# A change to a kernel

A Trainium2 kernel in raw Bass. Each change is traced through the code before it is run; then its result is given, and at the end why.

## The inputs

From the reference program:

~~~python
kernel_name = 'mk_macaron_d1_jaxref_r8_30e8dd'
_drawn_inputs = setup_inputs
def setup_inputs(seed: int=0):
    np.random.seed(seed)
    _w = jnp.asarray
    def _L0_attn_setup():
        import jax, jax.numpy as jnp
        import numpy as np
        B, T, D = (4, 256, 128)
        NUM_HEADS, HEAD_DIM = (16, 64)
        ROPE_THETA = 10000.0
        def precompute_freqs_cis(dim, max_seq_len, theta=10000.0):
            inv_freq = 1.0 / theta ** (jnp.arange(0, dim, 2, dtype=jnp.float32) / dim)
            freqs = jnp.outer(jnp.arange(max_seq_len, dtype=jnp.float32), inv_freq)
            return (jnp.cos(freqs), jnp.sin(freqs))
        def apply_rotary_emb(x, cos, sin):
            c = cos[None, None, :, :]
            s = sin[None, None, :, :]
            x1, x2 = jnp.split(x.astype(jnp.float32), 2, axis=-1)
            return jnp.concatenate([x1 * c - x2 * s, x1 * s + x2 * c], axis=-1).astype(x.dtype)
        key = jax.random.key(seed)
        ks = jax.random.split(key, 5)
        scale = 1.0 / np.sqrt(D)
        return {'x': jax.random.normal(ks[0], (B, T, D), dtype=jnp.float32), 'wq': jax.random.normal(ks[1], (NUM_HEADS * HEAD_DIM, D), dtype=jnp.float32) * scale, 'wk': jax.random.normal(ks[2], (NUM_HEADS * HEAD_DIM, D), dtype=jnp.float32) * scale, 'wv': jax.random.normal(ks[3], (NUM_HEADS * HEAD_DIM, D), dtype=jnp.float32) * scale, 'wo': jax.random.normal(ks[4], (D, NUM_HEADS * HEAD_DIM), dtype=jnp.float32) * scale}
    _L0_attn_in = _L0_attn_setup()
    def _L0_ffn_setup():
        import jax, jax.numpy as jnp
        import numpy as np
        DIM = 128
        HIDDEN = 384
        SCALE = 1.0 / 127.0
        def _dequant(w_int, dtype):
            return w_int.astype(dtype) * jnp.asarray(SCALE, dtype)
        key = jax.random.key(seed)
        k_x, k_g, k_u, k_d = jax.random.split(key, 4)
        x = jax.random.normal(k_x, (4, 256, DIM), dtype=jnp.float32)
        w_gate = jax.random.randint(k_g, (HIDDEN, DIM), -127, 128, dtype=jnp.int32)
        w_up = jax.random.randint(k_u, (HIDDEN, DIM), -127, 128, dtype=jnp.int32)
        w_down = jax.random.randint(k_d, (DIM, HIDDEN), -127, 128, dtype=jnp.int32)
        return {'x': x, 'w_gate': w_gate, 'w_up': w_up, 'w_down': w_down}
    _L0_ffn_in = _L0_ffn_setup()
    _d = {'L0_attn_x': _L0_attn_in['x'], 'L0_attn_wq': _L0_attn_in['wq'], 'L0_attn_wk': _L0_attn_in['wk'], 'L0_attn_wv': _L0_attn_in['wv'], 'L0_attn_wo': _L0_attn_in['wo'], 'L0_ffn_w_gate': _L0_ffn_in['w_gate'], 'L0_ffn_w_up': _L0_ffn_in['w_up'], 'L0_ffn_w_down': _L0_ffn_in['w_down']}
    _x0 = _d['L0_attn_x']
    _d['L0_attn_x'] = jax.random.normal(jax.random.fold_in(jax.random.key(seed), 1), (4, 1024, 128), dtype=_x0.dtype)
    del _x0
    return _d
def setup_inputs(seed=0):
    import zlib
    import numpy as np
    out = dict(_drawn_inputs(seed))
    spreads = {}
    factors = {'L0_attn_wq': 8.0, 'L0_attn_wk': 8.0, 'L0_attn_wv': 8.0, 'L0_attn_wo': 8.0}
    for name, (base, spread) in spreads.items():
        noise = np.random.default_rng([zlib.crc32(name.encode()), seed]).standard_normal(out[name].shape)
        drawn = base * np.exp(spread * noise) if base else spread * noise
        out[name] = jnp.asarray(drawn.astype(out[name].dtype))
    for name, factor in factors.items():
        out[name] = (out[name] * factor).astype(out[name].dtype)
    return out
~~~

## The kernel

This version passes the check below. Parts that the changes do not touch are left out, as marked.

~~~python
import concourse.bass as bass
from concourse import mybir
from contextlib import ExitStack
F32 = mybir.dt.float32
F32R = mybir.dt.float32r
BF16 = mybir.dt.bfloat16
INT32 = mybir.dt.int32
ACT = mybir.ActivationFunctionType
ALU = mybir.AluOpType
AX = mybir.AxisListType
BATCH, SEQ, DIM = 4, 1024, 128
HEADS, HEAD_DIM, HIDDEN = 16, 64, 384
TOKENS = BATCH * SEQ
ROPE_THETA = 10000.0
EPS = 1e-5
DEQUANT = 1.0 / 127.0
SCORE_SCALE = HEAD_DIM ** -0.5
P = 128
CHUNK = 512
N_CHUNKS = TOKENS // CHUNK
FF_TILES = HIDDEN // P
PAIRS = HEADS // 2
ALL_PAIRS = BATCH * PAIRS
BLOCKS = SEQ // P
HALF = HEAD_DIM // 2
MASKED = -1e30
EXP_AND_LN = "natural_log_exp_and_others"
def some(count):
    return not isinstance(count, int) or count > 0
def settle(engine):
    engine.nop(nofuse=True)
def for_each(engine, count, body):
    body(0)
    if count > 1:
        with engine.Fori(1, count) as i:
            body(i)
def macaron_half(nc, tag, x, x_arrived, x_rest_arrived, weights, mean_of, eps_col, mem_a, mem_b, banks, xn_out, x_out, stored, prefetch):
    (gate_high, gate_low), (up_high, up_low), w_down = weights
    with ExitStack() as ctx:
        def sem(name):
            return ctx.enter_context(nc.semaphore(f"{tag}_{name}"))
        def sb(name, shape, dt=F32):
            return ctx.enter_context(nc.sbuf_tensor(f"{tag}_{name}", shape, dt))
# ... lines 44 to 59 left out
        K = FF_TILES
        PAIRS_OF_CHUNKS = N_CHUNKS // 2
        def cols(c):
            return bass.ds(c * CHUNK, CHUNK)
        def all_chunks(engine, chunk):
            for u in range(2):
# ... lines 66 to 71 left out
        with nc.Block() as block:
            @block.tensor
            def _(pe):
# ... lines 75 to 92 left out
                def product(out, high, low, u, k):
                    w = slice(k * P, (k + 1) * P)
                    nc.tensor.matmul(out, high[:, w], xn_high[u][:], start=True, stop=False)
                    nc.tensor.matmul(out, high[:, w], xn_low[u][:], start=False, stop=False)
                    return nc.tensor.matmul(out, low[:, w], xn_high[u][:], start=False, stop=True)
                def chunk(i, u, first, last):
                    c = 2 * i + u
                    def gate_up(k):
                        n, m = K * c + k, K * u + k
                        if k == 0:
                            pe.wait_ge(low_done, c + 1)
                        if not (first and m < 2):
                            pe.wait_ge(silu_done, n - 1)
                        product(gate[m % 2][:], gate_high, gate_low, u, k).then_inc(gate_full, 1)
                        if not (first and m < 2):
                            pe.wait_ge(hidden_done, n - 1)
                        product(up[m % 2][:], up_high, up_low, u, k).then_inc(up_full, 1)
                    def down_of(k):
                        n, m = K * c + k, K * u + k
                        pe.wait_ge(hidden_done, n + 1)
                        if k == 0 and not (first and u == 0):
                            pe.wait_ge(x_done, c)
                        nc.tensor.matmul(down[:], w_down[:, k, :], hidden[m % 2], start=(k == 0),
                                         stop=(k == K - 1)).then_inc(down_done, 1)
                    gate_up(0)
                    if not last:
                        if first and u == 0 and x_rest_arrived is not None:
                            pe.wait_ge(x_rest_arrived, 16)
                        if norm_b and not first:
                            pe.wait_ge(centred_b_done, c - 1)
                        mean_a(c + 2)
                    gate_up(1)
                    down_of(0)
                    if norm_b and not first:
                        variance_b(c - 2)
                    gate_up(2)
                    if not last:
                        variance_a(c + 2)
                    down_of(1)
                    if norm_b and not (first and u == 0):
                        mean_b(c - 1, N_CHUNKS if last else c + 3)
                    down_of(2)
                if x_arrived is not None:
# ... lines 136 to 145 left out
            def _(act):
                def square_of_a(c):
                    act.wait_ge(centred_a_done, c + 1)
                    if some(c):
                        act.wait_ge(var_a_full, c)
                    nc.scalar.activation(square_a, centred_a, ACT.Square).then_inc(square_a_done, 1)
                def rstd_of_a(c):
                    act.wait_ge(var_a_full, c + 1)
                    if some(c):
                        act.wait_ge(xn_a_done, c)
                    nc.scalar.activation(rstd_a[:], var_a[:], ACT.Ln, bias=eps_col[:, 0:1]).then_inc(ln_a_done, 1)
                    act.wait_ge(ln_a_done, c + 1)
                    nc.scalar.activation(rstd_a[:], rstd_a[:], ACT.Exp, scale=-0.5).then_inc(rstd_a_done, 1)
                def square_of_b(c, u):
                    act.wait_ge(centred_b_done, c + 1)
                    if some(c):
                        act.wait_ge(var_b_full, c)
                    nc.scalar.activation(square_b, centred_b[u], ACT.Square).then_inc(square_b_done, 1)
                def rstd_of_b(c):
                    act.wait_ge(var_b_full, c + 1)
                    if some(c):
                        act.wait_ge(xn_b_done, c)
                    nc.scalar.activation(rstd_b[:], var_b[:], ACT.Ln, bias=eps_col[:, 0:1]).then_inc(ln_b_done, 1)
                    act.wait_ge(ln_b_done, c + 1)
                    nc.scalar.activation(rstd_b[:], rstd_b[:], ACT.Exp, scale=-0.5).then_inc(rstd_b_done, 1)
                def chunk(i, u, first, last):
                    c = 2 * i + u
                    def silu_of(k):
                        n, m = K * c + k, K * u + k
                        act.wait_ge(gate_full, n + 1)
                        if not (first and m < 2):
                            act.wait_ge(hidden_done, n - 1)
                        nc.scalar.activation(silu[m % 2], gate[m % 2][:], ACT.Silu).then_inc(silu_done, 1)
                    silu_of(0)
                    if not last:
                        square_of_a(c + 2)
                    silu_of(1)
                    silu_of(2)
                    if norm_b or not last:
                        act.preload_act_table_set(EXP_AND_LN)
                    if not last:
                        rstd_of_a(c + 2)
                    if norm_b and not first:
                        rstd_of_b(c - 2)
                    if norm_b and not (first and u == 0):
                        square_of_b(c - 1, 1 - u)
                act.preload_act_table_set(EXP_AND_LN)
                for c in range(2):
                    square_of_a(c)
                    rstd_of_a(c)
                all_chunks(act, chunk)
                if norm_b:
                    act.preload_act_table_set(EXP_AND_LN)
                    rstd_of_b(N_CHUNKS - 2)
                    square_of_b(N_CHUNKS - 1, 1)
                    rstd_of_b(N_CHUNKS - 1)
            @block.vector
            def _(dve):
                def centre_a(c):
                    dve.wait_ge(mean_a_full, c + 1)
                    if some(c):
                        dve.wait_ge(xn_a_done, c)
                    nc.vector.tensor_tensor(centred_a, x[:, cols(c)], mean[:], ALU.subtract).then_inc(centred_a_done, 1)
                def normalise_a(c, u, first):
                    dve.wait_ge(rstd_a_done, c + 1)
                    if some(c):
                        dve.wait_ge(low_done, c)
                    nc.vector.tensor_tensor(xn_a, centred_a, rstd_a[:], ALU.mult).then_inc(xn_a_done, 1)
                    dve.wait_ge(xn_a_done, c + 1)
                    if not first:
                        dve.wait_ge(up_full, K * (c - 1))
                    nc.vector.tensor_copy(xn_high[u][:], xn_a).then_inc(high_done, 1)
                    dve.wait_ge(high_done, c + 1)
                    nc.vector.tensor_tensor(xn_low[u][:], xn_a, xn_high[u][:].bitcast(F32), ALU.subtract).then_inc(low_done, 1)
                def centre_b(c, u):
                    dve.wait_ge(mean_b_full, c + 1)
                    if some(c - 1):
                        dve.wait_ge(xn_b_done, c - 1)
                    nc.vector.tensor_tensor(centred_b[u], x[:, cols(c)], mean[:], ALU.subtract).then_inc(centred_b_done, 1)
                def chunk(i, u, first, last):
                    c = 2 * i + u
                    def hidden_of(k):
                        n, m = K * c + k, K * u + k
                        dve.wait_ge(silu_done, n + 1)
                        dve.wait_ge(up_full, n + 1)
                        if not (first and m < 2):
                            dve.wait_ge(down_done, n - 1)
                        nc.vector.tensor_tensor(hidden[m % 2], silu[m % 2], up[m % 2][:], ALU.mult).then_inc(hidden_done, 1)
                    hidden_of(0)
                    if not last:
                        centre_a(c + 2)
                    hidden_of(1)
                    hidden_of(2)
                    if norm_b and not (first and u == 0):
                        centre_b(c - 1, 1 - u)
                    dve.wait_ge(down_done, K * (c + 1))
                    nc.vector.scalar_tensor_tensor(out=x[:, cols(c)], in0=down[:], scalar=0.5, in1=x[:, cols(c)],
                                                   op0=ALU.mult, op1=ALU.add).then_inc(x_done, 1)
                    if not last:
                        normalise_a(c + 2, u, False)
                if x_arrived is not None:
                    dve.wait_ge(x_arrived, 16)
                for c in range(2):
                    centre_a(c)
                    normalise_a(c, c, True)
                all_chunks(dve, chunk)
                if norm_b:
                    dve.wait_ge(x_done, N_CHUNKS)
                    centre_b(N_CHUNKS - 1, 1)
            if norm_b:
                @block.gpsimd
                def _(pool):
                    def body(i):
                        for u in range(2):
                            c = 2 * i + u
                            if some(i):
                                pool.wait_ge(stored[u], 16 * i)
                            pool.wait_ge(rstd_b_done, c + 1)
                            nc.gpsimd.tensor_tensor(xn_b[u], centred_b[u], rstd_b[:], ALU.mult).then_inc(xn_b_done, 1)
                    for_each(pool, PAIRS_OF_CHUNKS, body)
            @block.sync
            def _(sp):
                def body(i):
                    for u in range(2):
                        c = 2 * i + u
                        if norm_b:
                            sp.wait_ge(xn_b_done, c + 1)
                            sp.dma_start(xn_out[:, cols(c)], xn_b[u]).then_inc(stored[u], 16)
                        else:
                            sp.wait_ge(x_done, c + 1)
                            sp.dma_start(x_out[:, cols(c)], x[:, cols(c)]).then_inc(stored[u], 16)
                body(0)
                if prefetch is not None:
                    xn_cur, w_cur, w_pairs, loaded = prefetch
                    for u in range(2):
                        sp.wait_ge(stored[u], 16)
                    sp.dma_start(xn_cur[:, 0, :], xn_out[:, 0:SEQ]).then_inc(loaded[0], 16)
                    sp.dma_start(w_cur[:, 0, :], w_pairs[0]).then_inc(loaded[0], 16)
                with sp.Fori(1, PAIRS_OF_CHUNKS) as i:
                    body(i)
                if x_out is not None:
                    for u in range(2):
                        sp.wait_ge(stored[u], 16 * PAIRS_OF_CHUNKS)
def attention(nc, x, xn_dram, xn_stored, w_pairs, wo_pairs, xn_cur, w_cur, loaded, cos, sin, tables_arrived, constants,
# ... lines 290 to 292 left out
    with ctx:
        def sb(name, shape, dt=F32):
            return ctx.enter_context(nc.sbuf_tensor(name, shape, dt))
        def sem(name):
            return ctx.enter_context(nc.semaphore(name))
# ... lines 298 to 304 left out
        v_cur = sb("v_cur", [P, 2, BLOCKS, P])
        swapped = sb("swapped", [P, CHUNK])
        t_cos = sb("t_cos", [P, CHUNK])
        t_sin = sb("t_sin", [P, CHUNK])
        rotated = sb("rotated", [P, CHUNK])
        max_scratch = sb("max_scratch", [P, CHUNK])
        max_left = sb("max_left", [P, 2 * BLOCKS])
        max_all = sb("max_all", [P, 2 * BLOCKS])
        neg_max_rows = sb("neg_max_rows", [2 * BLOCKS, P], F32R)
        psum_p = [[sb(f"psum_p{c}{h}", [P, CHUNK]) for h in range(2)] for c in range(2)]
        ln_sum = sb("ln_sum", [P, CHUNK])
        inv_sum = sb("inv_sum", [P, 2, CHUNK])
        head_out = sb("head_out", [P, 2, CHUNK])
        probs = probs_mem[:].rearrange("p (s h c) -> p s h c", s=4, h=2)
        scores, out_bank = banks[0:2], banks[2:4]
        max_bank, proj_bank, norm_bank = banks[4:6], banks[6], banks[7]
        ahead_banks = banks[0:4]
        swapped_of, rotated_of = (swapped, inv_sum[:, 0, :]), (rotated, inv_sum[:, 1, :])
        t_cos_of, t_sin_of = (t_cos, head_out[:, 0, :]), (t_sin, head_out[:, 1, :])
        ones_done = sem("ones_done")
        wo_loaded = [sem(f"wo_loaded{u}") for u in range(2)]
        filled = [sem(f"filled{u}") for u in range(2)]
        v_copied = [sem(f"v_copied{u}") for u in range(2)]
        proj_full, proj_free = sem("proj_full"), sem("proj_free")
        swap_done, rope_done, add_done = sem("swap_done"), sem("rope_done"), sem("add_done")
        high_done, split_done = sem("high_done"), sem("split_done")
        max_full, max_free = sem("max_full"), sem("max_free")
        max_ready = sem("max_ready")
        scores_full, probs_done = sem("scores_full"), sem("probs_done")
        out_step, sum_step = sem("out_step"), sem("sum_step")
        norm_full, norm_free = sem("norm_full"), sem("norm_free")
        ln_sum_done, inv_done, head_done = sem("ln_sum_done"), sem("inv_done"), sem("head_done")
        STEPS = [(0, j) for j in (0, 1, 3, 2)] + [(1, j) for j in (0, 1, 7, 2, 6, 3, 5, 4)]
        LAST = [3, 11]
        NS = len(STEPS)
        DIAG = [s for s, (c, j) in enumerate(STEPS) if j >= 4 * c]
        SUMS = [s for s, (c, j) in enumerate(STEPS) if (c, j) != (1, 0)]
        MAX_TILES = [(h, i, c) for h in range(2) for i in range(BLOCKS) for c in range(i // 4 + 1)]
        NT = len(MAX_TILES) + 1
        TILES_OF_STEP = [3,3,3,3,3,3,3,3,0,0,0,0]
        FIRST_TILE = [sum(TILES_OF_STEP[:s]) for s in range(len(STEPS))]
        LAG = 2
        SLOTS = 4
        N_FILL = 16 * 14
        def first_col(s):
            c, j = STEPS[s]
            return max(0, P * (j - 4 * c))
        def proj_unit(p2, u, n):
            return 12 * p2 + 8 * u + n + 1
        def v_unit(quad, n):
            return 12 * quad + 4 + n + 1
        def sums_through(p, s):
            return len(SUMS) * p + len([t for t in SUMS if t <= s])
        def sums_before(p, s, back):
            return sums_through(p, s - back) if s >= back else sums_through(p - 1, s - back + NS)
        PROJ_AT = {1: 0, 3: 1, 5: 2, 7: 3}
        ROPE_AT = {s + 1: n for s, n in PROJ_AT.items()}
        SPLIT_AT = {s + 2: n for s, n in PROJ_AT.items()}
        ROWS_AT = 9
        V_AT = {(0, 9): 0, (0, 10): 1, (0, 11): 2, (1, 0): 3}
        block = ctx.enter_context(nc.Block())
        @block.tensor
        def _(pe):
            def project(p2, u, n, ahead=False):
                t, c = divmod(n, 2)
                if n == 0:
                    pe.wait_ge(loaded[u], 32 * (p2 + 1))
                freed = proj_unit(p2, u, 0 if ahead else n) - 1
                if some(freed):
                    pe.wait_ge(proj_free, freed)
                nc.tensor.matmul((ahead_banks[n] if ahead else proj_bank)[:], w_cur[:, u, t * P:(t + 1) * P], xn_cur[:, u, c * CHUNK:(c + 1) * CHUNK],
                                 start=True, stop=True).then_inc(proj_full, 1)
            def project_v(quad, n):
                if some(v_unit(quad, n) - 1):
                    pe.wait_ge(proj_free, v_unit(quad, n) - 1)
                for b in range(2):
                    last = nc.tensor.matmul(proj_bank[:, 256 * b:256 * (b + 1)],
                                            xn_cur[:, 0, (2 * n + b) * P:(2 * n + b + 1) * P], w_cur[:, 0, 256:512],
                                            start=True, stop=True)
                last.then_inc(proj_full, 1)
            def max_tile(p, u, k):
                h, i, c = MAX_TILES[k]
                w = CHUNK if c < i // 4 else P * (i % 4 + 1)
                if some(NT * p + k - 1 + (k == 0)):
                    pe.wait_ge(max_free, NT * p + k - 1 + (k == 0))
                rows = slice(HEAD_DIM * h, HEAD_DIM * (h + 1))
                nc.tensor.matmul(max_bank[k % 2][:, 0:w], high[u][0][rows, i * P:(i + 1) * P],
                                 high[u][1][rows, c * CHUNK:c * CHUNK + w], start=True, stop=True).then_inc(max_full, 1)
            def max_to_rows(p):
                pe.wait_ge(max_ready, p + 1)
                pe.wait_ge(max_free, NT * p + NT - 2)
                nc.tensor.matmul(max_bank[0][0:2 * BLOCKS, 0:P], max_all[:], ident[:], start=True, stop=True).then_inc(max_full, 1)
            def score(p, u, s, h):
                c, j = STEPS[s]
                x0 = first_col(s)
                q = slice(c * CHUNK + x0, (c + 1) * CHUNK)
                if some(2 * NS * p + 2 * s + h - 1):
                    pe.wait_ge(probs_done, 2 * NS * p + 2 * s + h - 1)
                nc.tensor.matmul(scores[h][:, x0:], k_hh[u][h][:, j * P:(j + 1) * P], q_hl[u][h][:, q], start=True, stop=False)
                if s in DIAG:
                    nc.tensor.matmul(scores[h][:, x0:x0 + P], ident16[:], mask16[:], start=False, stop=False)
                nc.tensor.matmul(scores[h][:, x0:], k_l1[u][h][:, j * P:(j + 1) * P], q_hm[u][h][:, q], start=False,
                                 stop=True).then_inc(scores_full, 1)
            def times_v(p, u, s):
                c, j = STEPS[s]
                x0 = first_col(s)
                if j == 0:
                    if some(2 * (p - 1) + c + 1):
                        pe.wait_ge(head_done, 2 * (p - 1) + c + 1)
                pe.wait_ge(probs_done, 2 * NS * p + 2 * s + 2)
                for h in range(2):
                    last = nc.tensor.matmul(out_bank[c][HEAD_DIM * h:HEAD_DIM * (h + 1), x0:],
                                            v_cur[:, u, j, HEAD_DIM * h:HEAD_DIM * (h + 1)], probs[:, s % SLOTS, h, x0:],
                                            start=(j == 0), stop=(s == LAST[c]))
                last.then_inc(out_step, 1)
            def sum_probs(p, c):
                pe.wait_ge(sum_step, sums_through(p, LAST[c]))
                if some(4 * p + 2 * c):
                    pe.wait_ge(norm_free, 4 * p + 2 * c)
                for h in range(2):
                    last = nc.tensor.matmul(norm_bank[HEAD_DIM * h:HEAD_DIM * (h + 1), :], ones64[:], psum_p[c][h][:],
                                            start=True, stop=True)
                last.then_inc(norm_full, 1)
            def project_out(p, i, u, c):
                if c == 0:
                    pe.wait_ge(wo_loaded[u], 16 * (i + 1))
                pe.wait_ge(head_done, 2 * p + c + 1)
                pe.wait_ge(norm_free, 4 * p + 2 * c + 1)
                nc.tensor.matmul(norm_bank[:], wo_cur[:, u, :], head_out[:, c, :], start=True, stop=True).then_inc(norm_full, 1)
            def pair(i, u, first, last):
                p = 2 * i + u
                has_prev, has_next, has_next2 = not (first and u == 0), not (last and u == 1), not last
                for s in range(NS):
                    if s == 0:
                        if first:
                            pe.wait_ge(ones_done, 4)
                        pe.wait_ge(filled[u], N_FILL * (i + 1))
                        pe.wait_ge(v_copied[u], 16 * (i + 1))
                    if s == 0 and has_next:
                        pe.wait_ge(split_done, 4 * (p + 2))
                    tiles = [FIRST_TILE[s] + k for k in range(TILES_OF_STEP[s]) if has_next]
                    for h in range(2):
                        score(p, u, s, h)
                        if tiles:
                            max_tile(p + 1, 1 - u, tiles.pop(0))
                    if s >= LAG:
                        times_v(p, u, s - LAG)
                    elif has_prev:
                        times_v(p - 1, 1 - u, s - LAG + NS)
                    for k in tiles:
                        max_tile(p + 1, 1 - u, k)
                    if s in PROJ_AT and has_next2:
                        project(i + 1, u, PROJ_AT[s])
                    if s == 2 and has_prev:
                        sum_probs(p - 1, 1)
                    if s == 4 and has_prev:
                        project_out(p - 1, i - 1 + u, 1 - u, 1)
                    if s == 6:
                        sum_probs(p, 0)
                    if s == 8:
                        project_out(p, i, u, 0)
                    if (u, s) in V_AT and has_next2:
                        project_v(i + 1, V_AT[u, s])
                    if s == ROWS_AT and has_next:
                        max_to_rows(p + 1)
            for n in range(4):
                project(0, 0, n, ahead=True)
            pe.wait_ge(split_done, 4)
            for k in range(NT - 1):
                max_tile(0, 0, k)
                if k % 3 == 1 and k < 12:
                    project_v(0, k // 3)
                elif k % 3 == 1:
                    project(0, 1, k // 3 - 4, ahead=True)
            max_to_rows(0)
            for u in range(2):
                pair(0, u, True, False)
            with pe.Fori(1, ALL_PAIRS // 2 - 1) as i:
                for u in range(2):
                    pair(i, u, False, False)
            for u in range(2):
                pair(ALL_PAIRS // 2 - 1, u, False, True)
            for s in range(NS - LAG, NS):
                times_v(ALL_PAIRS - 1, 1, s)
            sum_probs(ALL_PAIRS - 1, 1)
            project_out(ALL_PAIRS - 1, ALL_PAIRS // 2 - 1, 1, 1)
        @block.scalar
        def _(act):
            def swap(p2, u, n, ahead=False):
                act.wait_ge(proj_full, proj_unit(p2, u, n))
                used = 4 * (2 * p2 + u) + n - ahead
                if some(used):
                    act.wait_ge(rope_done, used)
                bank = ahead_banks[n] if ahead else proj_bank
                for g in range(4):
                    src = slice(HALF * (g ^ 1), HALF * (g ^ 1) + HALF)
                    last = nc.scalar.activation(swapped_of[ahead and n % 2][HALF * g:HALF * (g + 1), :], bank[src, :], ACT.Copy)
                last.then_inc(swap_done, 1)
            def keep_v(quad, n, copied0, copied1):
                act.wait_ge(proj_full, v_unit(quad, n))
                if n == 0:
                    if some(copied0):
                        act.wait_ge(v_copied[0], copied0)
                    if some(copied1):
                        act.wait_ge(v_copied[1], copied1)
                nc.scalar.activation(v_stage[:, 2 * n:2 * n + 2, :], proj_bank[:].rearrange("p (b d) -> p b d", b=2),
                                     ACT.Copy).then_inc(proj_free, 1)
            def exponentials(p, s, h):
                x0 = first_col(s)
                act.wait_ge(scores_full, 2 * NS * p + 2 * s + h + 1)
                if h == 0:
                    if some(NS * p + s - SLOTS + 1):
                        act.wait_ge(out_step, NS * p + s - SLOTS + 1)
                    if some(sums_before(p, s, SLOTS - 1)):
                        act.wait_ge(sum_step, sums_before(p, s, SLOTS - 1))
                nc.scalar.activation(probs[:, s % SLOTS, h, x0:], scores[h][:, x0:], ACT.Exp,
                                     scale=SCORE_SCALE).then_inc(probs_done, 1)
            def invert(p, c):
                act.wait_ge(norm_full, 4 * p + 2 * c + 1)
                if some(2 * p + c):
                    act.wait_ge(inv_done, 2 * p + c)
                nc.scalar.activation(ln_sum[:], norm_bank[:], ACT.Ln).then_inc(norm_free, 1)
                act.wait_ge(norm_free, 4 * p + 2 * c + 1)
                if some(2 * (p - 1) + c + 1):
                    act.wait_ge(head_done, 2 * (p - 1) + c + 1)
                nc.scalar.activation(inv_sum[:, c, :], ln_sum[:], ACT.Exp, scale=-1.0).then_inc(inv_done, 1)
            def pair(i, u, first, last):
                p = 2 * i + u
                has_prev, has_next2 = not (first and u == 0), not last
                for s in range(NS):
                    for h in range(2):
                        exponentials(p, s, h)
                    if s in PROJ_AT and has_next2:
                        swap(i + 1, u, PROJ_AT[s])
                    if s == 2 and has_prev:
                        invert(p - 1, 1)
                    if s == 6:
                        invert(p, 0)
                    if (u, s) in V_AT and has_next2:
                        keep_v(i + 1, V_AT[u, s], 16 * (i + 1), 16 * (i + 1))
            act.preload_act_table_set(EXP_AND_LN)
            for n in range(4):
                swap(0, 0, n, ahead=True)
            for n in range(4):
                keep_v(0, n, 0, 0)
            for n in range(4):
                swap(0, 1, n, ahead=True)
            for u in range(2):
                pair(0, u, True, False)
            with act.Fori(1, ALL_PAIRS // 2 - 1) as i:
                for u in range(2):
                    pair(i, u, False, False)
            for u in range(2):
                pair(ALL_PAIRS // 2 - 1, u, False, True)
            invert(ALL_PAIRS - 1, 1)
        @block.vector
        def _(dve):
            def rope_cos(p2, u, n, ahead=False):
                c, b = n % 2, ahead and n % 2
                m = 4 * (2 * p2 + u) + n
                dve.wait_ge(swap_done, m + 1)
                if some(m - ahead):
                    dve.wait_ge(add_done, m - ahead)
                bank = ahead_banks[n] if ahead else proj_bank
                nc.vector.tensor_tensor(t_cos_of[b][:], bank[:], cos[:, c * CHUNK:(c + 1) * CHUNK], ALU.mult).then_inc(proj_free, 1)
            def rope_sin(p2, u, n, ahead=False):
                c, b = n % 2, ahead and n % 2
                nc.vector.tensor_tensor(t_sin_of[b][:], swapped_of[b][:], sin[:, c * CHUNK:(c + 1) * CHUNK],
                                        ALU.mult).then_inc(rope_done, 1)
            def split_high(p2, u, n, ahead=False):
                t, c = divmod(n, 2)
                m = 4 * (2 * p2 + u) + n
                cols = slice(c * CHUNK, (c + 1) * CHUNK)
                if n == 0:
                    if some(N_FILL * p2):
                        dve.wait_ge(filled[u], N_FILL * p2)
                dve.wait_ge(add_done, m + 1)
                nc.vector.tensor_copy(high[u][t][:, cols], rotated_of[ahead and n % 2][:]).then_inc(high_done, 1)
            def split_low(p2, u, n, ahead=False):
                t, c = divmod(n, 2)
                m = 4 * (2 * p2 + u) + n
                cols = slice(c * CHUNK, (c + 1) * CHUNK)
                dve.wait_ge(high_done, m + 1)
                nc.vector.tensor_tensor(low[u][t][:, cols], rotated_of[ahead and n % 2][:],
                                        high[u][t][:, cols].bitcast(F32), ALU.subtract).then_inc(split_done, 1)
            def max_of(p, k):
                h, i, c = MAX_TILES[k]
                dve.wait_ge(max_full, NT * p + k + 1)
                col = slice(BLOCKS * h + i, BLOCKS * h + i + 1)
                if c < i // 4:
                    nc.vector.reduce_max(max_left[:, col], max_bank[k % 2][:], AX.X).then_inc(max_free, 1)
                else:
                    w = P * (i % 4 + 1)
                    if k:
# ... lines 599 to 603 left out
            def join_max(p):
                dve.wait_ge(max_free, NT * p + NT - 1)
                both = max_all[:].rearrange("p (h i) -> p h i", h=2)[:, :, 4:]
                left = max_left[:].rearrange("p (h i) -> p h i", h=2)[:, :, 4:]
                nc.vector.tensor_tensor(both, both, left, ALU.max).then_inc(max_ready, 1)
            def negate_rows(p, i, u):
                dve.wait_ge(max_full, NT * p + NT)
                if some(N_FILL * (i + u)):
                    dve.wait_ge(filled[1 - u], N_FILL * (i + u))
                nc.vector.tensor_scalar(neg_max_rows[:], max_bank[0][0:2 * BLOCKS, 0:P], -1.0, None,
                                        ALU.mult).then_inc(max_free, 1)
            def normalise(p, c):
                dve.wait_ge(inv_done, 2 * p + c + 1)
                dve.wait_ge(out_step, NS * p + LAST[c] + 1)
                if some(4 * (p - 1) + 2 * c + 2):
                    dve.wait_ge(norm_full, 4 * (p - 1) + 2 * c + 2)
                nc.vector.tensor_tensor(head_out[:, c, :], out_bank[c][:], inv_sum[:, c, :], ALU.mult).then_inc(head_done, 1)
            def add_to_x(p, batch, c):
                dve.wait_ge(norm_full, 4 * p + 2 * c + 2)
                cols = bass.ds(batch * SEQ + c * CHUNK, CHUNK)
                nc.vector.tensor_tensor(x[:, cols], norm_bank[:], x[:, cols], ALU.add).then_inc(norm_free, 1)
            def pair(i, u, first, last):
                p = 2 * i + u
                has_prev, has_next, has_next2 = not (first and u == 0), not (last and u == 1), not last
                for s in range(NS):
                    for k in range(3):
                        if has_next and k < TILES_OF_STEP[s]:
                            max_of(p + 1, FIRST_TILE[s] + k)
                        if has_next2:
                            if s in ROPE_AT and k == 2:
                                rope_cos(i + 1, u, ROPE_AT[s])
                                rope_sin(i + 1, u, ROPE_AT[s])
                            if s in SPLIT_AT and k == 2:
                                split_high(i + 1, u, SPLIT_AT[s])
                                split_low(i + 1, u, SPLIT_AT[s])
                    if s == ROWS_AT - 1 and has_next:
                        join_max(p + 1)
                    if s == ROWS_AT and has_next:
                        negate_rows(p + 1, i + u, 1 - u)
                    if s == 3 and has_prev:
                        normalise(p - 1, 1)
                    if s == 7:
                        normalise(p, 0)
                    if s == 5 and has_prev:
                        add_to_x(p - 1, (2 * i + u - 1) // PAIRS, 1)
                    if s == 9:
                        add_to_x(p, i // (PAIRS // 2), 0)
            def rotate_ahead(u):
                for n in range(5):
                    if n < 4:
                        rope_cos(0, u, n, ahead=True)
                        rope_sin(0, u, n, ahead=True)
                    if n > 0:
                        split_high(0, u, n - 1, ahead=True)
                        split_low(0, u, n - 1, ahead=True)
            dve.wait_ge(tables_arrived, 32)
            rotate_ahead(0)
            for k in range(NT - 1):
                max_of(0, k)
            join_max(0)
            negate_rows(0, 0, 0)
            rotate_ahead(1)
            for u in range(2):
                pair(0, u, True, False)
            with dve.Fori(1, ALL_PAIRS // 2 - 1) as i:
                for u in range(2):
                    pair(i, u, False, False)
            for u in range(2):
                pair(ALL_PAIRS // 2 - 1, u, False, True)
            normalise(ALL_PAIRS - 1, 1)
            add_to_x(ALL_PAIRS - 1, BATCH - 1, 1)
        @block.gpsimd
        def _(pool):
            def add_terms(p2, u, n, ahead=False):
                m, b = 4 * (2 * p2 + u) + n, ahead and n % 2
                pool.wait_ge(rope_done, m + 1)
                if some(m - ahead):
                    pool.wait_ge(split_done, m - ahead)
                nc.gpsimd.tensor_tensor(rotated_of[b][:], t_cos_of[b][:], t_sin_of[b][:], ALU.add).then_inc(add_done, 1)
            def add_probs(p, s):
                c, j = STEPS[s]
                x0 = first_col(s)
                if (c, j) == (1, 0):
                    return
                pool.wait_ge(probs_done, 2 * NS * p + 2 * s + 2)
                if j == 0 or (c, j) == (1, 1):
                    if some(4 * (p - 1) + 2 * c + 1):
                        pool.wait_ge(norm_full, 4 * (p - 1) + 2 * c + 1)
                else:
                    pool.wait_ge(sum_step, sums_through(p, s) - 1)
                if (c, j) == (0, 0):
                    settle(pool)
                for h in range(2):
                    new = probs[:, s % SLOTS, h, x0:]
                    acc = psum_p[c][h]
                    if (c, j) == (0, 0):
                        last = nc.gpsimd.tensor_copy(acc[:, 0:P], new[:, 0:P])
                    elif j == 1:
                        last = nc.gpsimd.tensor_tensor(acc[:, x0:], probs[:, (s - 1) % SLOTS, h, x0:], new, ALU.add)
                    else:
                        last = nc.gpsimd.tensor_tensor(acc[:, x0:], acc[:, x0:], new, ALU.add)
                last.then_inc(sum_step, 1)
            def pair(i, u, last):
                p = 2 * i + u
                for s in range(NS):
                    add_probs(p, s)
                    if s in ROPE_AT and not last:
                        add_terms(i + 1, u, ROPE_AT[s])
            for u in range(2):
                for h in range(2):
                    nc.gpsimd.memset(k_l1[u][h][HEAD_DIM:HEAD_DIM + 1, :].bitcast(F32), 1.0).then_inc(ones_done, 1)
            pool.wait_ge(ones_done, 4)
            for u in range(2):
                for n in range(4):
                    add_terms(0, u, n, ahead=True)
            for u in range(2):
                pair(0, u, False)
            with pool.Fori(1, ALL_PAIRS // 2 - 1) as i:
                for u in range(2):
                    pair(i, u, False)
            for u in range(2):
                pair(ALL_PAIRS // 2 - 1, u, True)
        @block.sync
        def _(sp):
            def load(p2, u, batch, w_index):
                sp.dma_start(xn_cur[:, u, :], xn_dram[:, bass.ds(batch * SEQ, SEQ)]).then_inc(loaded[u], 16)
                sp.dma_start(w_cur[:, u, :], w_pairs[w_index]).then_inc(loaded[u], 16)
            def load_wo(u, w_index):
                sp.dma_start(wo_cur[:, u, :], wo_pairs[w_index]).then_inc(wo_loaded[u], 16)
            def fill(p, u):
                (qh, kh), (ql, kl) = high[u], low[u]
                sp.wait_ge(split_done, 4 * p + 4)
                settle(sp)
                if some(2 * NS * (p - 1)):
                    sp.wait_ge(scores_full, 2 * NS * (p - 1))
                for h in range(2):
                    rows = slice(HEAD_DIM * h, HEAD_DIM * (h + 1))
                    for dst, src in ((k_hh[u][h][0:HEAD_DIM, :], kh), (k_hh[u][h][HEAD_DIM:P, :], kh),
                                     (q_hl[u][h][0:HEAD_DIM, :], qh), (q_hl[u][h][HEAD_DIM:P, :], ql),
                                     (k_l1[u][h][0:HEAD_DIM, :], kl), (q_hm[u][h][0:HEAD_DIM, :], qh)):
                        sp.dma_start(dst.bitcast(F32), src[rows, :].bitcast(F32)).then_inc(filled[u], 16)
            def copy_v(p, quad, u):
                sp.wait_ge(proj_free, v_unit(quad, 3))
                settle(sp)
                if some(NS * (p - 1)):
                    sp.wait_ge(out_step, NS * (p - 1))
                sp.dma_start(v_cur[:, u, :, :], v_stage[:, :, u * P:(u + 1) * P]).then_inc(v_copied[u], 16)
            def send_max(p, u):
                sp.wait_ge(max_free, NT * (p + 1))
                for h in range(2):
                    sp.dma_start(q_hm[u][h][HEAD_DIM:HEAD_DIM + 1, :].bitcast(F32),
                                 neg_max_rows[BLOCKS * h:BLOCKS * (h + 1), :].bitcast(F32)).then_inc(filled[u], 16)
            def pair(i, u, first, last):
                p = 2 * i + u
                if not (last and u == 1):
                    fill(p + 1, 1 - u)
                    copy_v(p + 1, i + u, 1 - u)
                    if not (last or (last is None and u == 1)):
                        sp.wait_ge(proj_full, proj_unit(i + 1, u, 0) - 1 if not u else v_unit(i + 1, 3))
                        load(i + 1 + u, 1 - u, (2 * i + u + 3) // PAIRS, (2 * i + u + 3) % PAIRS)
                    if not (first and u == 0):
                        sp.wait_ge(norm_full, 4 * (p - 1) + 4)
                    load_wo(1 - u, (2 * i + u + 1) % PAIRS)
                    send_max(p + 1, 1 - u)
            for u in range(2):
                sp.wait_ge(xn_stored[u], 16 * N_CHUNKS // 2)
            load(0, 1, 0, 1)
            load_wo(0, 0)
            fill(0, 0)
            copy_v(0, 0, 0)
            sp.wait_ge(proj_full, v_unit(0, 3))
            load(1, 0, 0, 2)
            send_max(0, 0)
            for u in range(2):
                pair(0, u, True, False)
            with sp.Fori(1, ALL_PAIRS // 2 - 2) as i:
                for u in range(2):
                    pair(i, u, False, False)
            for u in range(2):
                pair(ALL_PAIRS // 2 - 2, u, False, None)
            for u in range(2):
                pair(ALL_PAIRS // 2 - 1, u, False, True)
def macaron(nc, x_t, w_gate_t, w_up_t, w_down_t, w_pairs, wo_pairs, cos_d, sin_d, y_t):
    xn_dram = nc.dram_tensor("xn_scratch", [P, TOKENS], F32, kind="Internal").ap()
    ctx = ExitStack()
    with ctx:
        def sb(name, shape, dt=F32):
            return ctx.enter_context(nc.sbuf_tensor(name, shape, dt))
# ... lines 792 to 802 left out
        banks = [ctx.enter_context(nc.psum_tensor(f"bank{i}", [P, CHUNK], F32)) for i in range(8)]
        def sem(name):
            return ctx.enter_context(nc.semaphore(name))
# ... lines 806 to 808 left out
        with ExitStack() as setup:
            w_int = [setup.enter_context(nc.sbuf_tensor(f"w_int{n}", [P, HIDDEN], INT32)) for n in range(3)]
            w_float = [setup.enter_context(nc.sbuf_tensor(f"w_float{n}", [P, HIDDEN], F32)) for n in range(2)]
            arrived = [setup.enter_context(nc.semaphore(f"w_arrived{n}")) for n in range(3)]
            constants = setup.enter_context(nc.semaphore("constants"))
            dequantised, high_done, low_done = (setup.enter_context(nc.semaphore(n)) for n in (
# ... lines 815 to 817 left out
                def _(sp):
                    for n, w in enumerate((w_gate_t, w_up_t, w_down_t)):
                        sp.dma_start(w_int[n][:], w).then_inc(arrived[n], 16)
                        if n == 0:
                            sp.dma_start(x[:, 0:2 * CHUNK], x_t[:, 0:2 * CHUNK]).then_inc(x_arrived, 16)
                    sp.dma_start(x[:, 2 * CHUNK:], x_t[:, 2 * CHUNK:]).then_inc(x_rest_arrived, 16)
                    sp.dma_start(cos[:], cos_d).then_inc(tables_arrived, 16)
                    sp.dma_start(sin[:], sin_d).then_inc(tables_arrived, 16)
                @block.vector
                def _(dve):
                    nc.vector.memset(mean_of[:], 1.0 / DIM).then_inc(constants, 1)
                    nc.vector.memset(eps_col[:], EPS).then_inc(constants, 1)
                    nc.vector.memset(ones64[:], 1.0).then_inc(constants, 1)
                    nc.vector.memset(tri_mask[:], 0.0).then_inc(constants, 1)
                    nc.vector.memset(ident[:], 1.0).then_inc(constants, 1)
                    nc.vector.memset(ident16[:], 1.0).then_inc(constants, 1)
                    nc.vector.memset(mask16[:], 0.0).then_inc(constants, 1)
                    for n in range(2):
                        dve.wait_ge(arrived[n], 16)
                        nc.vector.tensor_scalar(w_float[n][:], w_int[n][:], DEQUANT, None, ALU.mult).then_inc(dequantised, 1)
                        dve.wait_ge(dequantised, n + 1)
                        high, low = split_weights[n]
                        nc.vector.tensor_copy(high[:], w_float[n][:]).then_inc(high_done, 1)
                        dve.wait_ge(high_done, n + 1)
                        nc.vector.tensor_tensor(low[:], w_float[n][:], high[:].bitcast(F32), ALU.subtract).then_inc(low_done, 1)
                    dve.wait_ge(arrived[2], 16)
                    nc.vector.tensor_scalar(w_down[:].rearrange("p k d -> p (k d)"), w_int[2][:], DEQUANT, None,
                                            ALU.mult).then_inc(dequantised, 1)
                    dve.wait_ge(low_done, 2)
                    dve.wait_ge(dequantised, 3)
                @block.gpsimd
                def _(pool):
                    pool.wait_ge(constants, 7)
                    for diagonal in (ident, ident16):
                        nc.gpsimd.affine_select(out=diagonal[:], in_=diagonal[:], compare_op=ALU.is_equal, fill=0.0, base=0,
                                                pattern=[[1, P]], channel_multiplier=-1).then_inc(constants, 1)
                    nc.gpsimd.affine_select(out=mask16[:], in_=mask16[:], compare_op=ALU.is_ge, fill=MASKED, base=0,
                                            pattern=[[1, P]], channel_multiplier=-1).then_inc(constants, 1)
                    tri = tri_mask[:, CHUNK - P:]
                    nc.gpsimd.affine_select(out=tri, in_=tri, compare_op=ALU.is_ge, fill=MASKED, base=0,
                                            pattern=[[-1, P]], channel_multiplier=1).then_inc(constants, 1)
                    pool.wait_ge(constants, 11)
# ... lines 860 to 862 left out
        v_stage = shared_b[:].rearrange("p (b d) -> p b d", d=256)
        macaron_half(nc, "first", x, x_arrived, x_rest_arrived, weights, mean_of, eps_col, mem_a, mem_b, banks, xn_dram, None,
                     xn_stored, (xn_cur, w_cur, w_pairs, loaded))
        attention(nc, x, xn_dram, xn_stored, w_pairs, wo_pairs, xn_cur, w_cur, loaded, cos, sin, tables_arrived,
# ... lines 867 to 869 left out
def kernel(L0_attn_x, L0_attn_wq, L0_attn_wk, L0_attn_wv, L0_attn_wo, L0_ffn_w_gate, L0_ffn_w_up, L0_ffn_w_down):
# ... lines 871 to 873 left out
    def per_pair(w, heads):
        return np.asarray(w).reshape(-1, heads * HEAD_DIM, DIM).transpose(0, 2, 1)
    wq, wk = per_pair(L0_attn_wq, 2), per_pair(L0_attn_wk, 2)
    wv = np.repeat(per_pair(L0_attn_wv, 4), 2, axis=0)
# ... lines 878 to 892 left out
    args = [nc.dram_tensor(n, a.shape, mybir.dt.from_np(a.dtype), kind="ExternalInput").ap() for n, a in arrays.items()]
    y_t = nc.dram_tensor("y_t", [P, TOKENS], F32, kind="ExternalOutput").ap()
    macaron(nc, *args, y_t)
    r = run_bass_kernel_spmd(nc, [arrays], core_ids=[0])
    return np.asarray(r.results[0]["y_t"]).T.reshape(BATCH, SEQ, DIM)
~~~

## The check

Each version is built for the chip and then run in the instruction-level simulator with its race detector on. The run must end, and the outputs must be finite and agree with the reference within bounds. A version can fail by a data race, a semaphore race, a deadlock, NaN or inf, wrong values, a read of memory that it has not written, or a refusal by the build. The simulator fills memory that was never written with NaN and refuses most reads of bytes that still belong to an earlier tile.

## Change 1, to the kernel above

~~~diff
--- before.py
+++ after.py
@@ -341,7 +341,7 @@
         SUMS = [s for s, (c, j) in enumerate(STEPS) if (c, j) != (1, 0)]
         MAX_TILES = [(h, i, c) for h in range(2) for i in range(BLOCKS) for c in range(i // 4 + 1)]
         NT = len(MAX_TILES) + 1
-        TILES_OF_STEP = [3,3,3,3,3,3,3,3,0,0,0,0]
+        TILES_OF_STEP = [3,3,3,2,3,2,3,3,2,0,0,0]
         FIRST_TILE = [sum(TILES_OF_STEP[:s]) for s in range(len(STEPS))]
         LAG = 2
         SLOTS = 4
@@ -350,18 +350,25 @@
             c, j = STEPS[s]
             return max(0, P * (j - 4 * c))
         def proj_unit(p2, u, n):
-            return 12 * p2 + 8 * u + n + 1
+            order = AHEAD_UNITS if isinstance(p2, int) and p2 == 0 else UNITS
+            return 12 * p2 + order.index((u, n)) + 1
         def v_unit(quad, n):
-            return 12 * quad + 4 + n + 1
+            order = AHEAD_UNITS if isinstance(quad, int) and quad == 0 else UNITS
+            return 12 * quad + order.index(("v", n)) + 1
         def sums_through(p, s):
             return len(SUMS) * p + len([t for t in SUMS if t <= s])
         def sums_before(p, s, back):
             return sums_through(p, s - back) if s >= back else sums_through(p - 1, s - back + NS)
-        PROJ_AT = {1: 0, 3: 1, 5: 2, 7: 3}
+        PROJ_AT = {1: 0, 3: 1, 6: 2, 9: 3}
         ROPE_AT = {s + 1: n for s, n in PROJ_AT.items()}
         SPLIT_AT = {s + 2: n for s, n in PROJ_AT.items()}
         ROWS_AT = 9
-        V_AT = {(0, 9): 0, (0, 10): 1, (0, 11): 2, (1, 0): 3}
+        V_AT = {(0, 5): 0, (0, 8): 1, (0, 11): 2, (1, 0): 3}
+        SUM_AT, NORMALISE_AT, OUT_AT, ADD_AT = (7, 2), (9, 3), (10, 4), (11, 5)
+        UNITS = [unit for u in range(2) for s in range(NS) for unit in
+                 [(u, PROJ_AT.get(s))] * (s in PROJ_AT) + [("v", V_AT.get((u, s)))] * ((u, s) in V_AT)]
+        AHEAD_UNITS = [(0, n) for n in range(4)] + [("v", n) for n in range(4)] + [(1, n) for n in range(4)]
+        FIRST_RIGHT = [c for _, _, c in MAX_TILES].index(1)
         block = ctx.enter_context(nc.Block())
         @block.tensor
         def _(pe):
@@ -385,6 +392,10 @@
             def max_tile(p, u, k):
                 h, i, c = MAX_TILES[k]
                 w = CHUNK if c < i // 4 else P * (i % 4 + 1)
+                if k == 0:
+                    pe.wait_ge(split_done, 4 * p + 3)
+                if k == FIRST_RIGHT:
+                    pe.wait_ge(split_done, 4 * p + 4)
                 if some(NT * p + k - 1 + (k == 0)):
                     pe.wait_ge(max_free, NT * p + k - 1 + (k == 0))
                 rows = slice(HEAD_DIM * h, HEAD_DIM * (h + 1))
@@ -440,8 +451,6 @@
                             pe.wait_ge(ones_done, 4)
                         pe.wait_ge(filled[u], N_FILL * (i + 1))
                         pe.wait_ge(v_copied[u], 16 * (i + 1))
-                    if s == 0 and has_next:
-                        pe.wait_ge(split_done, 4 * (p + 2))
                     tiles = [FIRST_TILE[s] + k for k in range(TILES_OF_STEP[s]) if has_next]
                     for h in range(2):
                         score(p, u, s, h)
@@ -455,13 +464,13 @@
                         max_tile(p + 1, 1 - u, k)
                     if s in PROJ_AT and has_next2:
                         project(i + 1, u, PROJ_AT[s])
-                    if s == 2 and has_prev:
+                    if s == SUM_AT[1] and has_prev:
                         sum_probs(p - 1, 1)
-                    if s == 4 and has_prev:
+                    if s == OUT_AT[1] and has_prev:
                         project_out(p - 1, i - 1 + u, 1 - u, 1)
-                    if s == 6:
+                    if s == SUM_AT[0]:
                         sum_probs(p, 0)
-                    if s == 8:
+                    if s == OUT_AT[0]:
                         project_out(p, i, u, 0)
                     if (u, s) in V_AT and has_next2:
                         project_v(i + 1, V_AT[u, s])
@@ -469,7 +478,6 @@
                         max_to_rows(p + 1)
             for n in range(4):
                 project(0, 0, n, ahead=True)
-            pe.wait_ge(split_done, 4)
             for k in range(NT - 1):
                 max_tile(0, 0, k)
                 if k % 3 == 1 and k < 12:
@@ -536,9 +544,9 @@
                         exponentials(p, s, h)
                     if s in PROJ_AT and has_next2:
                         swap(i + 1, u, PROJ_AT[s])
-                    if s == 2 and has_prev:
+                    if s == SUM_AT[1] and has_prev:
                         invert(p - 1, 1)
-                    if s == 6:
+                    if s == SUM_AT[0]:
                         invert(p, 0)
                     if (u, s) in V_AT and has_next2:
                         keep_v(i + 1, V_AT[u, s], 16 * (i + 1), 16 * (i + 1))
@@ -640,13 +648,13 @@
                         join_max(p + 1)
                     if s == ROWS_AT and has_next:
                         negate_rows(p + 1, i + u, 1 - u)
-                    if s == 3 and has_prev:
+                    if s == NORMALISE_AT[1] and has_prev:
                         normalise(p - 1, 1)
-                    if s == 7:
+                    if s == NORMALISE_AT[0]:
                         normalise(p, 0)
-                    if s == 5 and has_prev:
+                    if s == ADD_AT[1] and has_prev:
                         add_to_x(p - 1, (2 * i + u - 1) // PAIRS, 1)
-                    if s == 9:
+                    if s == ADD_AT[0]:
                         add_to_x(p, i // (PAIRS // 2), 0)
             def rotate_ahead(u):
                 for n in range(5):
~~~

### Trace

1. Hunks in order.
 - TILES_OF_STEP is redistributed: score tiles in max_bank (banks 4, 5), semaphores max_full and max_free.
 - proj_unit and v_unit take ranks from UNITS or AHEAD_UNITS: proj_full, proj_free, proj_bank (bank 6).
 - PROJ_AT, V_AT, SUM_AT, NORMALISE_AT, OUT_AT, ADD_AT move work between steps: proj_bank, norm_bank (bank 7), head_out, v_stage, x.
 - max_tile gains split_done waits at k == 0 and k == FIRST_RIGHT.
 - The PE pair loop drops `pe.wait_ge(split_done, 4 * (p + 2))` at s == 0; sum_probs and project_out use the new names.
 - The PE prologue drops `pe.wait_ge(split_done, 4)`.
 - ACT invert and DVE normalise and add_to_x use the new names.

2. Tile counts. 3+3+3+2+3+2+3+3+2 = 24, and MAX_TILES has 2 × (4 + 8) = 24, so NT = 25 as before. FIRST_TILE is 0, 3, 6, 9, 11, 14, 16, 19, 22, 24. The last tiles, 22 and 23, fall in s = 8. DVE runs its three-way k loop before `join_max` at s == ROWS_AT - 1 = 8, so both tiles are reduced by then. PE reaches max_to_rows at s = 9. The counts agree.

3. Unit ranks. UNITS by hand: u = 0 gives (0,0)=1 at s 1, (0,1)=2 at s 3, v0=3 at s 5, (0,2)=4 at s 6, v1=5 at s 8, (0,3)=6 at s 9, v2=7 at s 11. u = 1 gives v3=8 at s 0, then (1,0)=9, (1,1)=10, (1,2)=11, (1,3)=12. PE and ACT issue in exactly this order. AHEAD_UNITS gives 1..4, 5..8, 9..12, the old numbers, used only when p2 or quad is the integer 0. v3 is 8 in both lists, so `sp.wait_ge(proj_free, v_unit(quad, 3))` still means 12*quad + 8. Each non-ahead unit waits for proj_free at rank - 1, so the mixed DVE and ACT increments stay in sequence.

4. Are the load slots still free? For u = 0, SP waits proj_full 12(i+1), after (1,3) of batch i, the last reader of slot 1. For u = 1 it waits 12(i+1)+8, after v3; (0,0)..(0,3) have ranks up to 6. Slot 0 has no later reader, which settles the loads.

5. keep_v at s = 5 waits v_copied[1] at 16(i+1). Could this hang? The copy is copy_v(2i+1, i, 1), which waits out_step 24i. That count is met by times_v of pair 2i-1, issued by PE at s = 0 and 1 of pair 2i. The fill before it needs split_done 8i+8, reached in DVE pair 2i-1 at s = 11 (SPLIT_AT is 3, 5, 8, 11). None of these depends on ACT past s = 5, so there is no cycle.

6. Norm bank order. sum_probs(p,0) is at s 7, project_out(p,0) at s 10, add_to_x(p,0) at DVE s 11, then sum_probs(p,1) at s 2 of the next pair behind norm_free 4p+2. normalise(p,0) at s 9 follows invert at ACT s 7; head_out and norm_free waits are unchanged in value. load_wo still waits norm_full 4(p-1)+4, met at PE s 4. These agree.

7. The new max_tile waits. FIRST_RIGHT: tiles 0..3 are i = 0..3 with c = 0, tile 4 is (0,4,0), tile 5 is (0,4,1), so it is 5. Tiles 0..4 read query blocks 0..4 (n = 0, 1) and key chunk 0 (n = 2), so 4p + 3 covers them; tile 5 reads key chunk 1 (n = 3) and waits 4p + 4. DVE's split n = 3 writes columns 512:1024 of high[u][1] meanwhile, disjoint from 0:512. The operand reads are covered.

8. What else hung on the removed s == 0 wait? For p = 0 it was split_done 8, the end of rotate_ahead(1). `ahead_banks = banks[0:4]` and `scores, out_bank = banks[0:2], banks[2:4]` name the same PSUM. The prologue issues project(0, 1, n, ahead=True) at k = 13, 16, 19, 22 into banks 0..3. Bank 0 is then read by ACT's swap(0, 1, 0) and by DVE's rope_cos(0, 1, 0): `tensor_tensor(t_cos_of[b][:], bank[:], ...)`.

9. The first write over bank 0 is score(0, 0, 0, 0), `scores[0][:, 0:]`, whole bank. Its probs_done wait is `some(-1)`, so none is issued. The waits ahead of it in pair(0, 0): ones_done 4, filled[0] 224, v_copied[0] 16. Does any imply rope_cos(0, 1, 0)?
 - ones_done comes from pool memsets.
 - v_copied[0] rests on proj_free 8, the keep_v units; the rope of (0,1,0) is the ninth.
 - filled[0] needs fill(0,0), behind split_done 4, and send_max, behind max_free 25. The 25th is negate_rows(0, 0, 0), and DVE calls `rotate_ahead(1)` after it.
 - Earlier PE waits are max_ready 1, max_free at most 24, proj_free at most 8.
 None reaches the u = 1 rotation. The swap read is likewise unordered: PE's only tie to it would be proj_free 9 or swap_done, and neither is waited on.

10. Does the new wait in max_tile close it? The loop calls `score(p, u, s, h)` first and `max_tile(p + 1, 1 - u, tiles.pop(0))` after it. max_tile(1, 1, 0) waits split_done 7, so it protects score h = 1 (bank 1) and times_v (banks 2, 3): DVE issues rope n = 3 before split n = 2. It stands one matmul too late for bank 0. The Trainium skill's PSUM page adds that a TensorE write and another engine's read of one bank and quadrant at once is a collision, which the hardware does not arbitrate.

11. Later pairs: score there waits probs_done of the preceding scores, and banks 0..3 are not projection targets outside the prologue, so only pair 0 is exposed. The prologue's own removed split_done 4 is replaced by 3 at k = 0 and 4 at k = 5; project_v waits proj_free 4 by itself.

12. Weighing: the unit ranks, tile counts, norm bank and loads hold. One fault stands, in the first score of pair 0: the PE write of banks[0] has no ordering against the ACT and DVE reads of the ahead projection (0,1,0). The send_max DMA latency may let the reads finish first, so values may survive, but a detector that checks ordering should report it. The forecast is a data race on PSUM bank 0.

Verdict before the run: it fails with a data race (chance of passing: 9 in 100).

### Result

The version failed with a data race.

~~~text
PsumBankConflict: PSUM bank conflict (core 0): PE WRITE(bank0) and the earlier Activation READ(bank0) both use PSUM bank 0, partitions 0-31, and nothing orders them: the earlier instruction is Activation instruction #94 and engine PE is only synchronized with Activation instructions through #92.
Prior Instruction I-2550 : ACT Activation out=[dt.float32@swapped_set+16384:[[512, 32], [1, 512]]] in=[dt.float32@bank0_set:[[512, 32], [1, 512]], 0, 1, 0] func=ActivationFunctionType.Copy 
Current Instruction I-1028 :  PE Matmult wait:S[v_copied0]>=16 out=[dt.float32@bank0_set:[[512, 128], [1, 512]]] in=[dt.float32r@q_hl00_set:[[1024, 128], [1, 512]], dt.float32r@k_hh00_set:[[1024, 128], [1, 128]]] start_tensor_calc=True stop_tensor_calc=False tile_size=(128, 128) tile_position=(0, 0) 
~~~

## Trying a fix

Step 9 found this: the Matmult I-1028, waiting only `S[v_copied0]>=16`, is the first score; Activation #94 is a read of `swap(0, 1, 0)`, PE being synchronized through #92. The repair must order the ahead rotation before pair 0's first score; one wait there covers banks 0 to 3.

~~~diff
--- before.py
+++ after.py
@@ -450,4 +450,5 @@
                         if first:
                             pe.wait_ge(ones_done, 4)
+                            pe.wait_ge(split_done, 8)
                         pe.wait_ge(filled[u], N_FILL * (i + 1))
                         pe.wait_ge(v_copied[u], 16 * (i + 1))
~~~

The eighth split follows all four ropes of `rotate_ahead(1)`, and each rope follows its swap, so both engines' reads precede the score. The ahead projections are already issued, and DVE's path to eight needs nothing from pair 0, so no deadlock arises. Later pairs keep the finer waits in `max_tile`. The remaining risk is a fault in the interleaved units or the moved norm steps that this race hid; their counts retrace cleanly. Chance of passing: 88 in 100.

The patched version passed the check.

The run confirms that the wait orders the first score behind the ahead rotation and that no later fault shows in the check; the patched version was not run on a chip. It cures the fault but adds more order than needed: bank 0 needs the rope of n = 0, not all four splits. For pair 0 it restores the removed wait, giving up overlap of the first scores with that rotation. For u = 1 it is redundant. Proj_free waits before each bank's first use would be narrower.

## Why change 1 failed

The rule comes from the Trainium skill's PSUM page: engines that nothing orders must not share a bank and quadrant. Before the change, `pe.wait_ge(split_done, 4 * (p + 2))` protected the first write of banks 0 to 3 by the main loop. On a chip an overlap would raise an error and spoil reads; the send_max DMA latency may let the reads finish first, but nothing guarantees it (not run).

The trace in hindsight. The forecast was right, for the right cause. Steps 8 and 9 decided it.

Two statements are false. Step 9: "PE's only tie to it would be proj_free 9 or swap_done"; split_done 5 or more would also order it, and the patched version uses 8. Step 10: "It stands one matmul too late for bank 0"; score at s = 0 issues three matmuls into bank 0, since step 0 is in DIAG, so the wait stands three matmuls too late.

The DVE read in step 9 is unordered too, but the message does not name it; the patched version orders it as well. Step 9's list of earlier PE waits is also incomplete: it omits the loaded waits and split_done 3 and 4, none of which reaches the u = 1 rotation.

To carry over. When a wait is replaced by a later or narrower one, list every buffer the old wait protected besides its evident operand, here PSUM banks shared by a prologue and the main loop, and check that the first write to each still has an ordering wait before it.
